# A change to a kernel

A Trainium2 kernel in raw Bass. Each change is traced through the code before it is run; then its result is given, and at the end why.

## The inputs

From the reference program:

~~~python
kernel_name = 'mk_conv_preact_d2_conv_nchw256_0340c3'
~~~

The reference program's inputs, by name, type and shape:

~~~text
x: float32 [8, 256, 128, 128]
L0_conv_w1: float32 [64, 256]
L0_conv_b1: float32 [64]
L0_conv_wd: float32 [64, 1, 3, 3]
L0_conv_bd: float32 [64]
L0_conv_w2: float32 [144, 64]
L0_conv_b2: float32 [144]
L1_conv_Wq: float32 [256, 256]
L1_conv_bq: float32 [256]
L1_conv_Wk: float32 [256, 256]
L1_conv_bk: float32 [256]
L1_conv_Wv: float32 [256, 256]
L1_conv_bv: float32 [256]
~~~

## The kernel

This version passes the check below. Parts that the changes do not touch are left out, as marked.

~~~python
from contextlib import ExitStack
import concourse.bass as bass
from concourse import mybir
F32 = mybir.dt.float32
BF16 = mybir.dt.bfloat16
FP16 = mybir.dt.float16
I32 = mybir.dt.int32
ALU = mybir.AluOpType
ACT = mybir.ActivationFunctionType
P = 128
IMAGES, CH, ROWS, COLS = 8, 256, 128, 128
HALVES = CH // P
PIX = ROWS * COLS
TAPS = 9
KW = 3
GROUPS = 16
GC = CH // GROUPS
CR = 64
NW = TAPS * GROUPS
BR = 4
NB = ROWS // BR
TAIL = 3
LOADS = ((NB - TAIL + 1) // 2, (NB - TAIL) // 2)
BP = BR * COLS
PADW = COLS + 2
RING = 8
ROWT = KW * CH
FILLS = BR * HALVES // 4
PAIRS = ROWS // 2
HEADS = 8
GN_EPS = 1e-5
KSUM_EPS = 1e-6
EXPONENT = 0x7F800000
TINY = 1e-30
W_RANGE = 512.0
BIAS_ROWS = 96
PARTS = 3
DEN_COLS = 32
def two_block_kernel(nc, x, w1t, b1, wd, bd, w2t, b2, wk, bk, wqv_in, bq, bv, ident_in, gmean_in, headmask_in, densel_in, partsel_in, headsel_in, out):
    x_v = x.rearrange("b (h p) r c -> b p h (r c)", p=P)
    out_v = out.rearrange("b (h p) r c -> b p h (r c)", p=P)
    with ExitStack() as ctx:
        def sb(name, shape, dt=F32):
            return ctx.enter_context(nc.sbuf_tensor(name, shape, dt))
        def sem(name):
            return ctx.enter_context(nc.semaphore(name))
        X = sb("X", [P, HALVES, PIX])
        w1_s = sb("w1_s", [P, HALVES, P])
        b1_s = sb("b1_s", [P, 1])
        wd_s = sb("wd_s", [P, TAPS])
        wdiag = sb("wdiag", [P, 2, KW, P])
        zero_row = sb("zero_row", [P, PADW])
        bd_s = sb("bd_s", [P, 1])
# ... lines 54 to 80 left out
        w_last = sb("w_last", [P, 2, GROUPS])
        y = sb("y", [P, 2, KW, PADW])
        y_last = sb("y_last", [CR, COLS])
        y2 = sb("y2", [P, 2, 2, COLS])
        place = sb("place", [P, 2 * KW * CH])
        sums = place[:, :].rearrange("p (s k c) -> p s k c", s=2, k=KW)
        wqv = place[:, 0:HALVES * 2 * CH].rearrange("p (h m) -> p h m", h=HALVES)
        arena = sb("arena", [P, RING * ROWT + 2 * TAPS * CH])
        xt = arena[:, 0:RING * ROWT]
        ring = xt.rearrange("p (r k c) -> p r k c", r=RING, k=KW)
        prod = arena[:, RING * ROWT:].rearrange("p (s k c) -> p s k c", s=2, k=TAPS)
        at = [0]
        def piece(n):
            at[0] += n
            return arena[:, at[0] - n:at[0]]
# ... lines 96 to 98 left out
        XO = CH + 1
# ... lines 100 to 108 left out
        part_rest = piece(CH)[0:1, :]
        part_mid = piece(CH)[0:1, :].bitcast(BF16)[:, 0:CH]
        fold_end = at[0]
        at[0] = RING * ROWT + 2 * TAPS * CH - HALVES * (P + DEN_COLS) - BR * HALVES * P // 2
        fold_start = at[0]
        assert fold_end <= fold_start
        kv_w = piece(HALVES * P).rearrange("p (h n) -> p h n", h=HALVES)
        den_w = piece(HALVES * DEN_COLS).rearrange("p (h n) -> p h n", h=HALVES)
        headsel = piece(BR * HALVES * P // 2).bitcast(BF16).rearrange("p (c h n) -> p c h n", c=BR, h=HALVES)
        assert at[0] <= RING * ROWT + 2 * TAPS * CH
        at[0] = 0
        q_act = piece(2 * HALVES * BP).rearrange("p (s h n) -> p s h n", s=2, h=HALVES)
        q_sb = piece(2 * HALVES * BP).rearrange("p (s h n) -> p s h n", s=2, h=HALVES)
        rden_wide = piece(HALVES * BP).rearrange("p (h n) -> p h n", h=HALVES)
        ratio = piece(HALVES * BP).rearrange("p (h n) -> p h n", h=HALVES)
        rden = piece(P)
        rden_rest = piece(P)
        rden_high = piece(P // 2).bitcast(BF16)
        rden_parts = piece(P // 2).bitcast(BF16)
        tail = piece(TAIL * HALVES * BP).rearrange("p (t h n) -> p t h n", t=TAIL, h=HALVES)
        assert at[0] <= fold_start
        ksum_eps = sb("ksum_eps", [P, HALVES])
        w_max = sb("w_max", [P, 1])
        w_pow = sb("w_pow", [1, 2])
        ps = ctx.enter_context(nc.psum_tensor("ps", [P, 8, 512], F32))
        XT_BANK, W_BANK, INV_BANK = 0, 4, 6
        Y_BANK, Y2_BANK = 3, 3
        KZ_BANK, KT_BANK, KX_BANK = 0, 2, 4
        QZ_BANK, NUM_BANK, DEN_BANK, WIDE_BANK = 0, 4, 6, (7, 6)
        GN_BANK, SHIFT_BANK = 2, 6
        FOLD_BANK = 6
        const_loaded = sem("const_loaded")
        sel_loaded = sem("sel_loaded")
        w_loaded = sem("w_loaded")
        x_loaded = [sem("x_loaded0"), sem("x_loaded1")]
        tail_loaded = sem("tail_loaded")
        x_placed = sem("x_placed")
        out_stored = [sem("out_stored0"), sem("out_stored1")]
        init_done = sem("init_done")
        gn_in = sem("gn_in")
        gn_mm = sem("gn_mm")
        gn_root = sem("gn_root")
        gn_ready = sem("gn_ready")
        xn_ready = sem("xn_ready")
        y_mm = sem("y_mm")
        y_halo = sem("y_halo")
        y_evac = sem("y_evac")
        y2_mm = sem("y2_mm")
        y2_evac = sem("y2_evac")
        xt_mm = sem("xt_mm")
        xt_evac = sem("xt_evac")
        ring_clear = sem("ring_clear")
        w_ready = sem("w_ready")
        w_last_ready = sem("w_last_ready")
        last_made = sem("last_made")
        mult_two = sem("mult_two")
        mult_done = sem("mult_done")
        sum_two = sem("sum_two")
        sum_done = sem("sum_done")
        last_used = sem("last_used")
        inv_ready = sem("inv_ready")
        x1_done = sem("x1_done")
        w_max_in = sem("w_max_in")
        w_max_mm = sem("w_max_mm")
        w_scaled = sem("w_scaled")
        shift_mm = sem("shift_mm")
        bias_ready = sem("bias_ready")
        xs_ready = sem("xs_ready")
        kz_mm = sem("kz_mm")
        kt_mm = sem("kt_mm")
        kl_ready = sem("kl_ready")
        kt_evac = sem("kt_evac")
        k_ready = sem("k_ready")
        kx_done = sem("kx_done")
        fold_in = sem("fold_in")
        fold_mm = sem("fold_mm")
        qz_mm = sem("qz_mm")
        ql_ready = sem("ql_ready")
        qz_read = sem("qz_read")
        q_relu_ready = sem("q_relu_ready")
        q_ready = sem("q_ready")
        den_mm = sem("den_mm")
        rden_ready = sem("rden_ready")
        num_mm = sem("num_mm")
        wide_mm = sem("wide_mm")
        wide_evac = sem("wide_evac")
        num_read = sem("num_read")
        out_ready = sem("out_ready")
        N_CONST = 15
        block = ctx.enter_context(nc.Block())
        def images(eng, image):
            with eng.Fori(0, IMAGES - 1) as i:
                image(i, False)
            image(IMAGES - 1, True)
        def block_steps(eng, step):
            for s in range(-2, 2):
                step(s, s % 2)
            with eng.Fori(1, NB // 2 - 2) as j:
                step(2 * j, 0)
                step(2 * j + 1, 1)
            for s in range(NB - 4, NB):
                step(s, s % 2)
        def ahead(s, n):
            return not isinstance(s, int) or 0 <= s + n < NB
        def first(s, n):
            return isinstance(s, int) and s < n
        @block.sync
        def _(sp):
            for dst, src in ((w1_s[:, :, :], w1t.rearrange("(h p) n -> p h n", p=P)), (b1_s[:, :], b1), (wd_s[:, :], wd),
                             (bd_s[:, :], bd), (w2_s[:, :], w2t), (b2_row[:, :], b2),
                             (bq_s[:, :], bq), (bv_row[:, :], bv), (wk_raw, wk.rearrange("(h p) n -> p h n", p=P)), (bk_row, bk),
                             (ident[:, :], ident_in), (gmean[:, :], gmean_in), (headmask[:, :], headmask_in),
                             (densel[:, :, :], densel_in), (partsel[:, :], partsel_in)):
                sp.dma_start(dst, src).then_inc(const_loaded, 16)
            def load(i, t, par):
                sp.dma_start(X[:, :, bass.ds(t * BP, BP)], x_v[i, :, :, bass.ds(t * BP, BP)]).then_inc(x_loaded[par], 16)
            load(0, 0, 0)
            load(0, 1, 1)
            with sp.Fori(1, LOADS[1]) as j:
                sp.wait_ge(x_loaded[0], 16 * j)
                load(0, 2 * j, 0)
                sp.wait_ge(x_loaded[1], 16 * j)
                load(0, 2 * j + 1, 1)
            sp.wait_ge(x_loaded[0], 16 * LOADS[1])
            load(0, NB - TAIL - 1, 0)
            for t in range(NB - TAIL, NB):
                sp.dma_start(X[:, :, bass.ds(t * BP, BP)], x_v[0, :, :, bass.ds(t * BP, BP)]).then_inc(x_placed, 16)
            def image(i, last):
                def store(t, par):
                    sp.wait_ge(out_ready, NB * i + t + 1)
                    sp.dma_start(out_v[i, :, :, bass.ds(t * BP, BP)], X[:, :, bass.ds(t * BP, BP)]).then_inc(out_stored[par], 16)
                def next_load(t_half, par):
                    if not last:
                        sp.wait_ge(out_stored[par], 16 * (NB // 2 * i + t_half + 1))
                        sp.wait_ge(x_loaded[par], 16 * (LOADS[par] * (i + 1) + t_half))
                        load(i + 1, 2 * t_half + par, par)
                sp.wait_ge(x1_done, PAIRS * (i + 1))
                sp.dma_start(wqv, wqv_in.rearrange("(h p) n -> p h n", p=P)).then_inc(w_loaded, 16)
                sp.wait_ge(gn_ready, 2 * i + 2)
                sp.dma_start(headsel, headsel_in).then_inc(sel_loaded, 16)
                store(0, 0)
                store(1, 1)
                next_load(0, 0)
                with sp.Fori(1, LOADS[1]) as j:
                    store(2 * j, 0)
                    next_load(j - 1, 1)
                    store(2 * j + 1, 1)
                    next_load(j, 0)
                store(NB - TAIL - 1, 0)
                next_load(LOADS[1] - 1, 1)
                store(NB - TAIL, 1)
                next_load(LOADS[0] - 1, 0)
                def place_tail(t):
                    if not last:
                        sp.wait_ge(out_stored[t % 2], 16 * (NB // 2 * i + t // 2 + 1))
                        sp.dma_start(X[:, :, t * BP:(t + 1) * BP], tail[:, t - (NB - TAIL), :, :]).then_inc(x_placed, 16)
                store(NB - 2, 0)
                if not last:
                    sp.wait_ge(tail_loaded, 16 * TAIL * (i + 1))
                place_tail(NB - 3)
                store(NB - 1, 1)
                place_tail(NB - 2)
                place_tail(NB - 1)
            images(sp, image)
            for par in range(2):
                sp.wait_ge(out_stored[par], 16 * (NB // 2) * IMAGES)
        @block.gpsimd
        def _(pool):
            def image(i, last):
                def add_products(s, par, r):
                    row = BR * s + r
                    pool.wait_ge(mult_two, ROWS * i + row + 1)
                    if not (first(s, 1) and r < 2):
                        pool.wait_ge(inv_ready, ROWS * i + row - 1)
                    nc.gpsimd.tensor_tensor(sums[:, r % 2, :, :], prod[:, r % 2, 0:KW, :], prod[:, r % 2, KW:2 * KW, :],
                                            ALU.add).then_inc(sum_two, 1)
                    pool.wait_ge(w_last_ready, ROWS * i + row + 1)
                    if not (first(s, 1) and r < 2):
                        pool.wait_ge(last_used, ROWS * i + row - 1)
                    if r % 2 == 1 and not (isinstance(s, int) and s == NB - 1 and r == BR - 1):
                        pool.wait_ge(xt_evac, FILLS * (NB * i + s) + r // 2 + 2)
                    if first(s, 1) and r == 0:
                        pool.wait_ge(xt_evac, FILLS * NB * i + 1)
                    slot = (BR * par + r + 1) % RING
                    nc.gpsimd.tensor_tensor(
                        prod[:, r % 2, TAPS - 1, :].rearrange("p (g c) -> p g c", c=GC),
                        w_last[:, r % 2, :].unsqueeze(2).to_broadcast([P, GROUPS, GC]),
                        ring[:, slot, KW - 1, :].rearrange("p (g c) -> p g c", c=GC), ALU.mult).then_inc(last_made, 1)
                    pool.wait_ge(mult_done, ROWS * i + row + 1)
                    pool.wait_ge(sum_two, ROWS * i + row + 1)
                    nc.gpsimd.tensor_tensor(sums[:, r % 2, 0, :], sums[:, r % 2, 0, :], prod[:, r % 2, 2 * KW, :],
                                            ALU.add).then_inc(sum_done, 1)
                def add_block(s, par):
                    for r in range(BR):
                        add_products(s, par, r)
                add_block(0, 0)
                add_block(1, 1)
                with pool.Fori(1, NB // 2 - 1) as j:
                    add_block(2 * j, 0)
                    add_block(2 * j + 1, 1)
                add_block(NB - 2, 0)
                add_block(NB - 1, 1)
                def add_output(t):
                    xa = X[:, :, bass.ds(t * BP, BP)]
                    pool.wait_ge(num_read, NB * i + t + 1)
                    nc.gpsimd.tensor_tensor(xa, ratio[:, :, :], xa, ALU.add).then_inc(out_ready, 1)
                def q_sum(t, par):
                    for h in range(HALVES):
                        pool.wait_ge(q_relu_ready, 2 * (NB * i + t) + h + 1)
                        pool.wait_ge(ql_ready, 2 * (NB * i + t) + h + 1)
                        nc.gpsimd.tensor_tensor(q_sb[:, par, h, :], q_sb[:, par, h, :], q_act[:, par, h, :],
                                                ALU.add).then_inc(q_ready, 1)
                q_sum(0, 0)
                q_sum(1, 1)
                with pool.Fori(1, NB // 2) as j:
                    add_output(2 * j - 2)
                    q_sum(2 * j, 0)
                    add_output(2 * j - 1)
                    q_sum(2 * j + 1, 1)
                add_output(NB - 2)
                add_output(NB - 1)
            images(pool, image)
        @block.scalar
        def _(act):
            def gn_guess(n):
                act.wait_ge(gn_in, 3 * n + 3)
                nc.scalar.activation(gn_ln[:, :], gn_var[:, :], ACT.Ln)
                act.drain()
                nc.scalar.activation(gn_r0[:, :], gn_ln[:, :], ACT.Exp, scale=-0.5).then_inc(gn_root, 1)
            def normalise(i, b, par):
                if not first(b, 2):
                    act.wait_ge(xt_mm, FILLS * (NB * i + b - 1))
                for h in range(HALVES):
                    ins = nc.scalar.activation(
                        xn[:, par, h, :, 1:1 + COLS],
                        X[:, h, bass.ds(b * BP, BP)].rearrange("p (r c) -> p r c", r=BR),
                        ACT.Identity, bias=gn_shift[:, h:h + 1], scale=gn_rstd[:, h:h + 1])
                ins.then_inc(xn_ready, 1)
            def y_out(i, b, par):
                act.wait_ge(y_mm, NB * i + b + 1)
                yp = ps[:, Y_BANK, 0:2 * COLS].rearrange("p (r c) -> p r c", r=2)
                def put(lo, dst, src):
                    return nc.scalar.activation(dst, src, ACT.Identity, bias=b1_s[lo:lo + CR, :])
                if first(b, 1):
                    nc.scalar.copy(y[0:CR, par, 0, :], zero_row[0:CR, :])
                else:
                    put(CR, y[CR:P, 1 - par, 2:3, 1:1 + COLS], yp[CR:P, 0:1, :]).then_inc(y_halo, 1)
                    nc.scalar.copy(y[0:CR, par, 0, 1:1 + COLS], y_last[:, :])
                put(CR, y[CR:P, par, 0:2, 1:1 + COLS], yp[CR:P, :, :])
                put(0, y[0:CR, par, 1:3, 1:1 + COLS], yp[0:CR, :, :])
                if not (isinstance(b, int) and b == 0):
                    act.drain()
                put(0, y_last[:, :], yp[0:CR, 1, :]).then_inc(y_evac, 1)
                if isinstance(b, int) and b == NB - 1:
                    nc.scalar.copy(y[CR:P, par, 2, :], zero_row[CR:P, :]).then_inc(y_halo, 1)
            def y2_out(i, b, par):
                act.wait_ge(y2_mm, NB * i + b + 1)
                nc.scalar.activation(y2[:, par, :, :], ps[:, Y2_BANK, 0:2 * COLS].rearrange("p (r c) -> p r c", r=2),
                                     ACT.Identity, bias=bd_s[:, :]).then_inc(y2_evac, 1)
            def xt_out(i, b, par, f):
                if not first(b, 2):
                    act.wait_ge(mult_done, ROWS * i + BR * b - 5 + 2 * f)
                if first(b, 1) and f == 0:
                    act.wait_ge(ring_clear, i + 1)
                act.wait_ge(xt_mm, FILLS * (NB * i + b) + f + 1)
                r = par * BR + 2 * f
                nc.scalar.copy(ring[:, r:r + 2, :, :].rearrange("p r k c -> p (r k c)"),
                               ps[:, XT_BANK:XT_BANK + 3, :].rearrange("p b n -> p (b n)")).then_inc(xt_evac, 1)
            def softplus_log(dst, z, scale=1.0, bias=0.0, z_read=None):
                ins = nc.scalar.activation(dst, z, ACT.Abs, scale=scale, bias=bias)
                if z_read is not None:
                    ins.then_inc(z_read, 1)
                act.drain()
                nc.scalar.activation(dst, dst, ACT.Exp, scale=-1.0)
                act.drain()
                return nc.scalar.activation(dst, dst, ACT.Ln, bias=1.0)
# ... lines 385 to 387 left out
            def image(i, last):
# ... lines 389 to 391 left out
                def step(s, par):
                    if isinstance(s, int) and s == 1:
                        act.wait_ge(x_placed, 16 * TAIL * (i + 1))
                    starts = isinstance(s, int) and s < 0
                    if ahead(s, 2):
                        y_out(i, s + 2, par)
                    if isinstance(s, int) and s == -2:
                        xt_out(i, 0, 0, 0)
                        xt_out(i, 0, 0, 1)
                    if ahead(s, 1):
# ... lines 402 to 404 left out
                        if not starts:
                            xt_out(i, s + 1, 1 - par, 1)
                    if ahead(s, 3) and not (isinstance(s, int) and s == -2):
                        normalise(i, s + 3, 1 - par)
                block_steps(act, step)
                gn_guess(2 * i + 1)
                def k_pair(u, par):
                    act.wait_ge(kz_mm, PAIRS * i + u + 1)
                    if not first(u, 2):
                        act.wait_ge(k_ready, PAIRS * i + u - 1)
                    softplus_log(k_act[:, par, :], ps[:, KZ_BANK + par, :], k_unscale[:, 1:2]).then_inc(kl_ready, 1)
                    act.wait_ge(kt_mm, PAIRS * i + u + 1)
                    if not first(u, 2):
                        act.wait_ge(kx_done, PAIRS * i + u - 1)
                    nc.scalar.copy(xt_sb[:, par, :, 0:CH], ps[:, KT_BANK + par, :].rearrange("p (t m) -> p t m", t=2)
                                   ).then_inc(kt_evac, 1)
# ... lines 421 to 425 left out
                def q_log(t, par):
                    for h in range(HALVES):
                        act.wait_ge(qz_mm, 2 * (NB * i + t) + h + 1)
                        softplus_log(q_act[:, par, h, :], ps[:, QZ_BANK + 2 * par + h, :],
                                     bias=q_bias[:, h:h + 1], z_read=qz_read).then_inc(ql_ready, 1)
                def wide_out(t):
                    for h in range(HALVES):
                        act.wait_ge(wide_mm, 2 * (NB * i + t) + h + 1)
                        if h == 0 and not first(t, 1):
                            act.wait_ge(num_read, NB * i + t)
                        nc.scalar.copy(rden_wide[:, h, :], ps[:, WIDE_BANK[h], :]).then_inc(wide_evac, 1)
# ... lines 437 to 455 left out
        def _(dve):
            def stat(t):
                for h in range(HALVES):
                    nc.vector.bn_stats(stats[:, h, bass.ds(t, 1), :], X[:, h, bass.ds(t * BP, BP)])
            def stat_loaded(n, t, t_half, par):
                dve.wait_ge(x_loaded[par], 16 * (LOADS[par] * n + t_half + 1))
                stat(t)
            def groupnorm_start():
                dve.drain()
                for h in range(HALVES):
                    ins = nc.vector.bn_aggr(mean_var[:, h, :], stats[:, h, :, :].rearrange("p t s -> p (t s)"))
                ins.then_inc(gn_in, 1)
            def groupnorm_end(n, meanwhile=None):
# ... lines 469 to 477 left out
                nc.vector.scalar_tensor_tensor(gn_var[:, :], ps[:, GN_BANK, 4:6], GN_EPS, gn_avg[:, :],
                                               ALU.add, ALU.add).then_inc(gn_in, 1)
                if meanwhile is not None:
                    meanwhile()
# ... lines 482 to 485 left out
                dve.drain()
                nc.vector.tensor_scalar(gn_t[:, :], gn_t[:, :], -0.5, 1.5, ALU.mult, ALU.add)
                dve.drain()
                nc.vector.tensor_tensor(gn_rstd[:, :], gn_r0[:, :], gn_t[:, :], ALU.mult)
                dve.drain()
                nc.vector.tensor_scalar(gn_neg[:, :], gn_mean[:, :], -1.0, None, ALU.mult)
                nc.vector.scalar_tensor_tensor(gn_shift[:, :], gn_mean[:, :], -1.0, gn_rstd[:, :],
                                               ALU.mult, ALU.mult).then_inc(gn_ready, 1)
            def in_parts(parts, row, n):
                dve.drain()
                nc.vector.tensor_copy(parts[0:1, 0:n], row)
                dve.drain()
                nc.vector.tensor_tensor(part_rest[:, 0:n], row, parts[0:1, 0:n], ALU.subtract)
                dve.drain()
                nc.vector.tensor_copy(part_mid[:, 0:n], part_rest[:, 0:n])
                dve.drain()
                nc.vector.tensor_copy(parts[32:33, 0:n], part_mid[:, 0:n])
                nc.vector.tensor_tensor(part_rest[:, 0:n], part_rest[:, 0:n], part_mid[:, 0:n], ALU.subtract)
                dve.drain()
                return nc.vector.tensor_copy(parts[64:65, 0:n], part_rest[:, 0:n])
            nc.vector.memset(y[:, :, :, :], 0.0)
            nc.vector.memset(wdiag[:, :, :, :], 0.0)
            nc.vector.memset(b2_parts[:, :], 0.0)
            nc.vector.memset(k_parts[:, :], 0.0)
            nc.vector.memset(one_row, 1.0)
            nc.vector.memset(ones_bf[:, :], 1.0)
            nc.vector.memset(zero_row[:, :], 0.0)
            nc.vector.memset(xn[:, :, :, :, 0:1], 0.0)
            nc.vector.memset(xn[:, :, :, :, PADW - 1:PADW], 0.0)
            dve.wait_ge(const_loaded, 16 * N_CONST)
            dve.drain()
            for half in range(2):
                lane = slice(half * CR, (half + 1) * CR)
                for e in range(2):
                    for o in range(2):
                        kh = 2 * e + half - o
                        if not 0 <= kh < KW:
                            continue
                        for kw in range(KW):
                            nc.vector.tensor_scalar(wdiag[lane, e, kw, o * CR:(o + 1) * CR], ident[lane, lane],
                                                    wd_s[lane, kh * KW + kw:kh * KW + kw + 1], None, ALU.mult)
            in_parts(b2_parts, b2_row[:, :], NW).then_inc(init_done, 1)
            nc.vector.tensor_reduce(w_max[:, :], wk_raw.rearrange("p h m -> p (h m)"), mybir.AxisListType.X, ALU.max,
                                    apply_absolute_value=True).then_inc(w_max_in, 1)
            dve.wait_ge(w_max_mm, 1)
            nc.vector.tensor_reduce(w_pow[:, 0:1], ps[0:1, GN_BANK, 0:P], mybir.AxisListType.X, ALU.max)
            dve.drain()
            nc.vector.tensor_scalar(w_pow[:, 0:1], w_pow[:, 0:1], TINY, None, ALU.max)
            dve.drain()
            nc.vector.tensor_scalar(w_pow[:, 0:1].bitcast(I32), w_pow[:, 0:1].bitcast(I32), EXPONENT, None, ALU.bitwise_and)
            dve.drain()
            nc.vector.tensor_scalar(w_pow[:, 1:2], w_pow[:, 0:1], 1.0 / W_RANGE, None, ALU.mult)
            dve.drain()
            nc.vector.reciprocal(w_pow[:, 0:1], w_pow[:, 1:2]).then_inc(w_max_in, 1)
            dve.wait_ge(w_max_mm, 2)
            nc.vector.tensor_copy(k_unscale[:, :], ps[:, GN_BANK, 0:2])
            dve.drain()
            nc.vector.tensor_scalar(wk_raw, wk_raw, k_unscale[:, 0:1], None, ALU.mult)
            nc.vector.tensor_scalar(bk_row, bk_row, k_unscale[0:1, 0:1], None, ALU.mult)
            dve.drain()
            nc.vector.tensor_copy(wk_parts[:, 0, :, :], wk_raw)
            dve.drain()
            nc.vector.tensor_tensor(wk_parts[:, 1, :, :], wk_raw, wk_parts[:, 0, :, :], ALU.subtract)
            in_parts(k_parts, bk_row, CH)
            with dve.Fori(0, LOADS[1]) as j:
                stat_loaded(0, 2 * j, j, 0)
                stat_loaded(0, 2 * j + 1, j, 1)
            stat_loaded(0, NB - TAIL - 1, LOADS[0] - 1, 0)
            dve.wait_ge(x_placed, 16 * TAIL)
            for t in range(NB - TAIL, NB):
                stat(t)
            groupnorm_start()
            groupnorm_end(0)
            def image(i, last):
                def products(s, par, r):
                    row = BR * s + r
                    dve.wait_ge(w_ready, ROWS * i + row + 1)
                    if not (first(s, 1) and r < 2):
                        dve.wait_ge(sum_done, ROWS * i + row - 1)
                    nc.vector.tensor_copy(w_last[:, r % 2, :], ps[:, W_BANK + r % 2, NW - GROUPS:NW]).then_inc(w_last_ready, 1)
                    def multiply(lo, hi, slot):
                        kws = min(hi - lo, KW)
                        places = ring[:, slot:slot + (hi - lo + KW - 1) // KW, 0:kws, :]
                        return nc.vector.tensor_tensor(
                            prod[:, r % 2, lo:hi, :].rearrange("p k (g c) -> p (k g) c", c=GC),
                            ps[:, W_BANK + r % 2, GROUPS * lo:GROUPS * hi].unsqueeze(2).to_broadcast(
                                [P, GROUPS * (hi - lo), GC]),
                            places.rearrange("p r k (g c) -> p (r k g) c", c=GC), ALU.mult)
                    if first(s, 1) and r == 0:
                        dve.wait_ge(xt_evac, FILLS * NB * i + 1)
                    above = (BR * par + r - 1) % RING
                    if above == RING - 1:
                        multiply(0, KW, above)
                        multiply(KW, 2 * KW, 0).then_inc(mult_two, 1)
                    else:
                        multiply(0, 2 * KW, above).then_inc(mult_two, 1)
                    if r % 2 == 1 and not (isinstance(s, int) and s == NB - 1 and r == BR - 1):
                        dve.wait_ge(xt_evac, FILLS * (NB * i + s) + r // 2 + 2)
                    if not (first(s, 1) and r < 2):
                        dve.wait_ge(last_used, ROWS * i + row - 1)
                    multiply(2 * KW, TAPS - 1, (BR * par + r + 1) % RING).then_inc(mult_done, 1)
                def add_rows(s, pair):
                    q = 2 * s + pair
                    dve.wait_ge(inv_ready, ROWS * i + 2 * q + 2)
                    xa = X[:, :, bass.ds(q * 2 * COLS, 2 * COLS)]
                    nc.vector.tensor_tensor(xa, ps[:, INV_BANK + pair, :].rearrange("p (h n) -> p h n", h=2), xa,
                                            ALU.add).then_inc(x1_done, 1)
                def step(s, par):
                    if not ahead(s, 0):
                        return
                    products(s, par, 0)
                    products(s, par, 1)
                    if not first(s, 1):
                        add_rows(s - 1, 1)
                    products(s, par, 2)
                    if isinstance(s, int) and s == NB - 1:
                        nc.vector.memset(xt[:, 0:ROWT], 0.0)
                        dve.drain()
                    products(s, par, 3)
                    if not first(s, 1):
                        dve.wait_ge(x1_done, PAIRS * i + 2 * s)
                        stat(s - 1)
                    add_rows(s, 0)
                nc.vector.memset(ring[:, RING - 1, :, :], 0.0).then_inc(ring_clear, 1)
                dve.drain()
                dve.wait_ge(x_placed, 16 * TAIL * (i + 1))
                block_steps(dve, step)
                add_rows(NB - 1, 1)
                dve.drain()
                stat(NB - 1)
                groupnorm_start()
                groupnorm_end(2 * i + 1)
                nc.vector.memset(xt_sb[:, :, :, CH:XO], 1.0)
                def split_x(u, par):
                    if not first(u, 2):
                        dve.wait_ge(kt_mm, PAIRS * i + u - 1)
                    for h in range(HALVES):
                        nc.vector.tensor_scalar(xs[:, par, h, :], X[:, h, bass.ds(u * 2 * COLS, 2 * COLS)],
                                                gn_rstd[:, h:h + 1], gn_shift[:, h:h + 1], ALU.mult, ALU.add)
                    dve.drain()
                    nc.vector.tensor_copy(x_parts[:, par, 0, :, :], xs[:, par, :, :])
                    dve.drain()
                    nc.vector.tensor_tensor(x_parts[:, par, 1, :, :], xs[:, par, :, :], x_parts[:, par, 0, :, :],
                                            ALU.subtract).then_inc(xs_ready, 1)
                def k_sum(u, par):
                    dve.wait_ge(kl_ready, PAIRS * i + u + 1)
                    if not first(u, 2):
                        dve.wait_ge(kx_done, PAIRS * i + u - 1)
                    k = k_sb[:, par, :, :].rearrange("p t m -> p (t m)")
                    nc.vector.tensor_scalar(k, ps[:, KZ_BANK + par, :], k_unscale[:, 1:2], 0.0, ALU.mult, ALU.max)
                    dve.drain()
                    nc.vector.tensor_tensor(k, k, k_act[:, par, :], ALU.add).then_inc(k_ready, 1)
                dve.drain()
                split_x(0, 0)
# ... lines 640 to 645 left out
                dve.wait_ge(shift_mm, i + 1)
                nc.vector.tensor_tensor(q_bias[:, :], ps[:, SHIFT_BANK, 0:HALVES], bq_s[:, :], ALU.add).then_inc(bias_ready, 1)
                with dve.Fori(1, PAIRS // 2) as j:
                    split_x(2 * j, 0)
# ... lines 650 to 657 left out
                dve.drain()
                nc.vector.tensor_scalar(ksum_eps[:, :], kx_sb[:, :, CH], KSUM_EPS, None, ALU.add)
                dve.drain()
                for h in range(HALVES):
# ... lines 662 to 669 left out
                def q_relu(t, par):
                    for h in range(HALVES):
                        dve.wait_ge(qz_read, 2 * (NB * i + t) + h + 1)
                        nc.vector.tensor_scalar(q_sb[:, par, h, :], ps[:, QZ_BANK + 2 * par + h, :], q_bias[:, h:h + 1], 0.0,
                                                ALU.add, ALU.max).then_inc(q_relu_ready, 1)
                def reciprocals(t):
                    dve.wait_ge(den_mm, NB * i + t + 1)
                    nc.vector.reciprocal(rden, ps[:, DEN_BANK, 0:P])
                    dve.drain()
                    nc.vector.tensor_copy(rden_high, rden)
                    dve.drain()
                    nc.vector.scalar_tensor_tensor(rden_rest, rden_high, partsel[:, 0:1], rden, ALU.mult, ALU.add)
                    dve.drain()
                    nc.vector.tensor_copy(rden_high, rden_rest)
                    dve.drain()
                    nc.vector.scalar_tensor_tensor(rden_parts, rden_high, partsel[:, 1:2], rden_rest,
                                                   ALU.mult, ALU.add).then_inc(rden_ready, 1)
                def output(t):
                    dve.wait_ge(num_mm, NB * i + t + 1)
                    dve.wait_ge(wide_evac, 2 * (NB * i + t + 1))
                    if not first(t, 1):
                        dve.wait_ge(out_ready, NB * i + t)
                    nc.vector.tensor_tensor(ratio[:, :, :], ps[:, NUM_BANK:NUM_BANK + 2, :], rden_wide[:, :, :],
                                            ALU.mult).then_inc(num_read, 1)
                LAG = 4
# ... lines 695 to 729 left out
        def _(pe):
            mm = nc.tensor.matmul
            def groupnorm(n):
                pe.wait_ge(gn_in, 3 * n + 1)
                mm(ps[:, GN_BANK, 0:4], gmean[:, :], mean_var[:, :, :].rearrange("p h s -> p (h s)"),
                   start=True, stop=True).then_inc(gn_mm, 1)
                pe.wait_ge(gn_in, 3 * n + 2)
                mm(ps[:, GN_BANK, 4:6], gmean[:, :], gn_dev[:, :], start=True, stop=True).then_inc(gn_mm, 1)
            pe.wait_ge(init_done, 1)
            pe.wait_ge(w_max_in, 1)
            mm(ps[0:1, GN_BANK, 0:P], w_max[:, :], ident[:, :], start=True, stop=True).then_inc(w_max_mm, 1)
            pe.wait_ge(w_max_in, 2)
            mm(ps[:, GN_BANK, 0:2], one_row, w_pow[:, :], start=True, stop=True).then_inc(w_max_mm, 1)
            groupnorm(0)
            def image(i, last):
                def y_of(b, par):
                    pe.wait_ge(xn_ready, NB * i + b + 1)
                    if not first(b, 1):
                        pe.wait_ge(y_evac, NB * i + b)
                    if not first(b, 2):
                        pe.wait_ge(y2_evac, NB * i + b - 1)
                    for h in range(HALVES):
                        for half in range(2):
                            lane = slice(half * CR, (half + 1) * CR)
                            ins = mm(ps[lane, Y_BANK, 0:2 * COLS].rearrange("p (r c) -> p r c", r=2), w1_s[:, h, lane],
                                     xn[:, par, h, 1 - half::2, 1:1 + COLS], start=(h == 0), stop=(h == HALVES - 1))
                    ins.then_inc(y_mm, 1)
                def fill(b, par, f):
                    if not (first(b, 1) and f == 0):
                        pe.wait_ge(xt_evac, FILLS * (NB * i + b) + f)
                    for c in range(2 * KW * HALVES):
                        r, kw, h = 2 * f + c // (KW * HALVES), c // HALVES % KW, c % HALVES
                        ins = mm(ps[:, XT_BANK + c // 4, c % 4 * P:(c % 4 + 1) * P], xn[:, par, h, r, kw:kw + COLS], ident[:, :],
                                 start=True, stop=True, is_transpose=True)
                    ins.then_inc(xt_mm, 1)
                def depthwise(b, par):
                    pe.wait_ge(y_halo, NB * i + b + 1)
                    pe.wait_ge(y_evac, NB * (i + 1) if isinstance(b, int) and b == NB - 1 else NB * i + b + 2)
                    if not first(b, 1):
                        pe.wait_ge(y2_evac, NB * i + b)
                    for e in range(2):
                        for kw in range(KW):
                            ins = mm(ps[:, Y2_BANK, 0:2 * COLS].rearrange("p (r c) -> p r c", r=2), wdiag[:, e, kw, :],
                                     y[:, par, e:e + 2, kw:kw + COLS], start=(e == 0 and kw == 0),
                                     stop=(e == 1 and kw == KW - 1))
                    ins.then_inc(y2_mm, 1)
                def weights(s, par, pair):
                    row = BR * s + 2 * pair
                    if pair == 0:
                        pe.wait_ge(y2_evac, NB * i + s + 1)
                    if not (first(s, 1) and pair == 0):
                        pe.wait_ge(mult_done, ROWS * i + row)
                    for r in range(2):
                        mm(ps[:, W_BANK + r, 0:NW], ones_bf[:, 0:P], b2_parts[:, :], start=True, stop=False)
                    for r in range(2):
                        lane = slice(r * CR, (r + 1) * CR)
                        mm(ps[:, W_BANK + r, 0:NW], y2[lane, par, pair, :], w2_s[lane, :],
                           start=False, stop=True).then_inc(w_ready, 1)
                def gather_last(s, par, r):
                    pe.wait_ge(last_made, ROWS * i + BR * s + r + 1)
                    if not first(s, 1) and r % 2 == 0:
                        pe.wait_ge(x1_done, PAIRS * i + 2 * s + r // 2 - 1)
                    pe.wait_ge(mult_done, ROWS * i + BR * s + r + 1)
                    for h in range(HALVES):
                        o = h * 256 + (r % 2) * P
                        for k in (TAPS - 2, TAPS - 1):
                            ins = mm(ps[:, INV_BANK + r // 2, o:o + P], prod[:, r % 2, k, h * P:(h + 1) * P], ident[:, :],
                                     start=(r % 2 == 0 and h == 0 and k == TAPS - 2), stop=False, is_transpose=True)
                    ins.then_inc(last_used, 1)
                def gather(s, par, r):
                    pe.wait_ge(sum_done, ROWS * i + BR * s + r + 1)
                    for h in range(HALVES):
                        o = h * 256 + (r % 2) * P
                        for k in range(KW):
                            ins = mm(ps[:, INV_BANK + r // 2, o:o + P], sums[:, r % 2, k, h * P:(h + 1) * P], ident[:, :],
                                     start=False, stop=(r % 2 == 1 and h == 1 and k == KW - 1), is_transpose=True)
                    ins.then_inc(inv_ready, 1)
                def step(s, par):
                    now, before, nxt, nxt2 = ahead(s, 0), ahead(s, -1), ahead(s, 1), ahead(s, 2)
                    if not now:
                        y_of(s + 2, par)
                        if s == -2:
                            for f in range(FILLS):
                                fill(0, 0, f)
                        else:
                            depthwise(0, 0)
                        return
                    weights(s, par, 0)
                    if before:
                        gather_last(s - 1, 1 - par, 2)
                        gather(s - 1, 1 - par, 2)
                        gather_last(s - 1, 1 - par, 3)
                        gather(s - 1, 1 - par, 3)
                    if nxt2:
                        y_of(s + 2, par)
                    if nxt:
                        fill(s + 1, 1 - par, 0)
                    weights(s, par, 1)
                    gather_last(s, par, 0)
                    gather(s, par, 0)
                    if nxt:
                        depthwise(s + 1, 1 - par)
                    gather_last(s, par, 1)
                    gather(s, par, 1)
                    if nxt:
                        fill(s + 1, 1 - par, 1)
                block_steps(pe, step)
                for r in (2, 3):
                    gather_last(NB - 1, 1, r)
                    gather(NB - 1, 1, r)
                groupnorm(2 * i + 1)
                def k_of(u, par):
                    pe.wait_ge(xs_ready, PAIRS * i + u + 1)
                    if not first(u, 2):
                        pe.wait_ge(k_ready, PAIRS * i + u - 1)
                    for t in range(2):
                        z = ps[:, KZ_BANK + par, t * CH:(t + 1) * CH]
                        mm(z, ones_bf[:, 0:P], k_parts[:, :], start=True, stop=False)
                        for h in range(HALVES):
                            for xp, wp in ((0, 0), (0, 1), (1, 0)):
                                ins = mm(z, x_parts[:, par, xp, h, t * P:(t + 1) * P], wk_parts[:, wp, h, :],
                                         start=False, stop=(h == 1 and xp == 1))
                    ins.then_inc(kz_mm, 1)
                    if not first(u, 2):
                        pe.wait_ge(kt_evac, PAIRS * i + u - 1)
                    for t in range(2):
                        for h in range(HALVES):
                            o = t * CH + h * P
                            ins = mm(ps[:, KT_BANK + par, o:o + P], xs[:, par, h, t * P:(t + 1) * P], ident[:, :],
                                     start=True, stop=True, is_transpose=True)
                    ins.then_inc(kt_mm, 1)
                def kx_add(u, par):
                    pe.wait_ge(k_ready, PAIRS * i + u + 1)
                    pe.wait_ge(kt_evac, PAIRS * i + u + 1)
                    for t in range(2):
                        for h in range(HALVES):
                            ins = mm(ps[:, KX_BANK + h, 0:XO], k_sb[:, par, t, h * P:(h + 1) * P], xt_sb[:, par, t, :],
                                     start=(first(u, 1) and t == 0), stop=(isinstance(u, int) and u == PAIRS - 1 and t == 1))
                    ins.then_inc(kx_done, 1)
                k_of(0, 0)
# ... lines 870 to 883 left out
                def q_of(t, par, h):
                    if not first(t, 2):
                        pe.wait_ge(q_ready, 2 * (NB * i + t) + h - 3)
                    z = ps[:, QZ_BANK + 2 * par + h, :]
                    for ih in range(HALVES):
                        ins = mm(z, wqv[:, ih, h * P:(h + 1) * P], X[:, ih, bass.ds(t * BP, BP)], start=(ih == 0), stop=(ih == 1))
                    ins.then_inc(qz_mm, 1)
                q_of(0, 0, 0)
                pe.wait_ge(fold_in, 3 * i + 1)
                for h in range(HALVES):
                    mm(ps[0:1, FOLD_BANK, h * P:(h + 1) * P], kx_sb[:, h, CH:XO], ident[:, :], start=True, stop=True)
                for ih in range(HALVES):
                    for h in range(HALVES):
                        o = ih * CH + h * P
                        ins = mm(ps[:, FOLD_BANK + 1, o:o + P], kx_sb[:, h, ih * P:(ih + 1) * P], ident[:, :],
                                 start=True, stop=True, is_transpose=True)
                ins.then_inc(fold_mm, 1)
                q_of(0, 0, 1)
                pe.wait_ge(fold_in, 3 * i + 2)
                for h in range(HALVES):
                    kv = ps[:, FOLD_BANK, h * P:(h + 1) * P]
                    for ih in range(HALVES):
                        mm(kv, kxt_sb[:, ih, h * P:(h + 1) * P], wqv[:, ih, CH + h * P:CH + (h + 1) * P],
                           start=(ih == 0), stop=False)
                    ins = mm(kv, ksum_row[:, h * P:(h + 1) * P], bv_row[:, h * P:(h + 1) * P],
                             start=False, stop=True)
                ins.then_inc(fold_mm, 1)
                pe.wait_ge(fold_in, 3 * i + 3)
                def denominators(t, par):
                    pe.wait_ge(q_ready, 2 * (NB * i + t) + 2)
                    if not first(t, 1):
                        pe.wait_ge(wide_evac, 2 * (NB * i + t))
                    for h in range(HALVES):
                        for c in range(BR):
                            ins = mm(ps[32 * c:32 * c + DEN_COLS, DEN_BANK, 0:P], den_w[:, h, :],
                                     q_sb[:, par, h, c * P:(c + 1) * P], start=(h == 0), stop=(h == 1),
                                     tile_position=(0, 32 * c))
                    ins.then_inc(den_mm, 1)
                def numerators(t, par):
                    if not first(t, 1):
                        pe.wait_ge(num_read, NB * i + t)
                    for h in range(HALVES):
                        ins = mm(ps[:, NUM_BANK + h, :], kv_w[:, h, :], q_sb[:, par, h, :], start=True, stop=True)
                    ins.then_inc(num_mm, 1)
                def widen(t):
                    pe.wait_ge(rden_ready, NB * i + t + 1)
                    for h in range(HALVES):
                        for c in range(BR):
                            ins = mm(ps[:, WIDE_BANK[h], c * P:(c + 1) * P], headsel[:, c, h, :], rden_parts[:, :],
                                     start=True, stop=True)
                        ins.then_inc(wide_mm, 1)
                def c_step(t, par, more):
                    if more:
                        q_of(t + 1, 1 - par, 0)
                    denominators(t, par)
                    if more:
                        q_of(t + 1, 1 - par, 1)
                    numerators(t, par)
                    widen(t)
                pe.wait_ge(sel_loaded, 16 * (i + 1))
                c_step(0, 0, True)
                c_step(1, 1, True)
                with pe.Fori(1, NB // 2 - 1) as j:
                    c_step(2 * j, 0, True)
                    c_step(2 * j + 1, 1, True)
                c_step(NB - 2, 0, True)
                c_step(NB - 1, 1, False)
                if not last:
                    groupnorm(2 * i + 2)
                    pe.wait_ge(num_read, NB * (i + 1))
            images(pe, image)
_OUT = "out_dram"
def kernel(**inputs):
# ... lines 957 to 960 left out
    w1t = a["L0_conv_w1"].T
    w2t = a["L0_conv_w2"].reshape(GROUPS, TAPS, CR).transpose(2, 1, 0).reshape(CR, NW)
    arrays = {
        "x": a["x"],
        "w1t": np.concatenate([w1t, w1t], axis=1),
        "b1": np.concatenate([a["L0_conv_b1"]] * 2).reshape(P, 1),
        "wd": np.concatenate([a["L0_conv_wd"].reshape(CR, TAPS)] * 2),
        "bd": np.concatenate([a["L0_conv_bd"]] * 2).reshape(P, 1),
        "w2t": np.concatenate([w2t, w2t]),
        "b2": a["L0_conv_b2"].reshape(GROUPS, TAPS).T.reshape(1, NW),
        "wk": a["L1_conv_Wk"].T,
        "bk": a["L1_conv_bk"].reshape(1, CH),
# ... lines 973 to 989 left out
    arrays = {f"{k}_in": np.ascontiguousarray(v) for k, v in arrays.items()}
    nc = bacc.Bacc("TRN2", target_bir_lowering=False, num_devices=1)
    args = [nc.dram_tensor(k, v.shape, mybir.dt.from_np(v.dtype), kind="ExternalInput").ap() for k, v in arrays.items()]
    args.append(nc.dram_tensor(_OUT, (IMAGES, CH, ROWS, COLS), F32, kind="ExternalOutput").ap())
# ... lines 994 to 997 left out
~~~

## The check

Each version is built for the chip and then run in the instruction-level simulator with its race detector on. The run must end, and the outputs must be finite and agree with the reference within bounds. A version can fail by a data race, a semaphore race, a deadlock, NaN or inf, wrong values, a read of memory that it has not written, or a refusal by the build. The simulator fills memory that was never written with NaN and refuses most reads of bytes that still belong to an earlier tile.

## Change 1, to the kernel above

~~~diff
--- before.py
+++ after.py
@@ -163,7 +163,6 @@
         last_made = sem("last_made")
         mult_two = sem("mult_two")
         mult_done = sem("mult_done")
-        sum_two = sem("sum_two")
         sum_done = sem("sum_done")
         last_used = sem("last_used")
         inv_ready = sem("inv_ready")
@@ -281,7 +280,7 @@
                     if not (first(s, 1) and r < 2):
                         pool.wait_ge(inv_ready, ROWS * i + row - 1)
                     nc.gpsimd.tensor_tensor(sums[:, r % 2, :, :], prod[:, r % 2, 0:KW, :], prod[:, r % 2, KW:2 * KW, :],
-                                            ALU.add).then_inc(sum_two, 1)
+                                            ALU.add).then_inc(sum_done, 1)
                     pool.wait_ge(w_last_ready, ROWS * i + row + 1)
                     if not (first(s, 1) and r < 2):
                         pool.wait_ge(last_used, ROWS * i + row - 1)
@@ -294,10 +293,6 @@
                         prod[:, r % 2, TAPS - 1, :].rearrange("p (g c) -> p g c", c=GC),
                         w_last[:, r % 2, :].unsqueeze(2).to_broadcast([P, GROUPS, GC]),
                         ring[:, slot, KW - 1, :].rearrange("p (g c) -> p g c", c=GC), ALU.mult).then_inc(last_made, 1)
-                    pool.wait_ge(mult_done, ROWS * i + row + 1)
-                    pool.wait_ge(sum_two, ROWS * i + row + 1)
-                    nc.gpsimd.tensor_tensor(sums[:, r % 2, 0, :], sums[:, r % 2, 0, :], prod[:, r % 2, 2 * KW, :],
-                                            ALU.add).then_inc(sum_done, 1)
                 def add_block(s, par):
                     for r in range(BR):
                         add_products(s, par, r)
@@ -792,9 +787,9 @@
                     pe.wait_ge(mult_done, ROWS * i + BR * s + r + 1)
                     for h in range(HALVES):
                         o = h * 256 + (r % 2) * P
-                        for k in (TAPS - 2, TAPS - 1):
+                        for k in range(2 * KW, TAPS):
                             ins = mm(ps[:, INV_BANK + r // 2, o:o + P], prod[:, r % 2, k, h * P:(h + 1) * P], ident[:, :],
-                                     start=(r % 2 == 0 and h == 0 and k == TAPS - 2), stop=False, is_transpose=True)
+                                     start=(r % 2 == 0 and h == 0 and k == 2 * KW), stop=False, is_transpose=True)
                     ins.then_inc(last_used, 1)
                 def gather(s, par, r):
                     pe.wait_ge(sum_done, ROWS * i + BR * s + r + 1)
~~~

### Trace

1. Hunks in order.
 - Semaphore `sum_two` is deleted.
 - On Pool, the add of `prod` planes 0:3 and 3:6 into `sums[:, r % 2]` now increments `sum_done`.
 - On Pool, the third instruction goes. It added plane 6 into `sums[:, r % 2, 0]`, and its waits on `mult_done` and `sum_two` go with it.
 - On PE, `gather_last` transposes planes 6, 7 and 8 instead of 7 and 8 into `INV_BANK + r // 2`. The start flag moves to plane 6.

2. Arithmetic. Before, the nine planes arrived as three sums (plane 6 folded into sum 0) plus planes 7 and 8. Now three sums hold planes 0 to 5, and PE adds 6, 7, 8. `range(2 * KW, TAPS)` is 6, 7, 8, so each tap is counted once. For r=0, h=0, k=6 alone has the start flag; for r=1 none has it. The first transpose clears the bank's bits and later ones overwrite where the bit is clear and add where it is set, as before. No tap is lost, and the operands stay fp32 in SBUF against `ident`.

3. Is plane 6 ready for PE? `multiply(2 * KW, TAPS - 1, ...)` writes planes 6 and 7 and increments `mult_done`. `gather_last` has `pe.wait_ge(mult_done, ROWS * i + BR * s + r + 1)`. Plane 8 is covered by `last_made`. That closes the read side.

4. Can DVE overwrite plane 6 too early? Row 2 rewrites parity 0 after `last_used >= 1`, which is incremented after row 0's last transpose of planes 6 to 8. Row 66 waits for 65, and row 127 for 126. Planes 0:6 are rewritten after `sum_done >= row - 1`; that count means row-2's sum has finished reading them. Both are ordered.

5. `sums` reuse: Pool waits `inv_ready >= row - 1` before writing parity r%2, so row-2's gather is finished. `gather` waits `sum_done >= row + 1`, which now reports all three planes complete. Nothing else writes `sums` in that phase. The single count per row is kept, so no wait runs short and no cycle appears.

6. Ring reuse by ACT: Pool's multiply for row R reads slot (R+1)%8. ACT refilling block b with f waits `mult_done >= 4b-5+2f`, i.e. row 4b-6+2f. That row's last DVE multiply waited `last_used >= 4b-7+2f`, so row 4b-8+2f's `gather_last` ran, which waited for its `last_made`. The Pool read of the slot is ordered without the removed instruction.

7. What else did the old `sum_done` protect? `w_last[:, r % 2, :]` is written by DVE straight after `dve.wait_ge(sum_done, ROWS * i + row - 1)`. Its reader is Pool's plane 8 multiply. Formerly `sum_done` for row R came from the instruction behind that multiply. Now it comes from the instruction in front of it. Is another edge present?
 - Row 2, image 0: DVE needs `w_ready >= 3` and `sum_done >= 1`. The latter fires when Pool's row 0 first add ends; Pool's row 0 multiply, reading `w_last[:, 0]`, may only then be starting.
 - `w_ready >= 3` comes from `weights(0, 0, 1)`, which waits `mult_done >= 2`. PE issues it before `gather_last(0, 0, 0)`, the first wait on `last_made >= 1`.
 - DVE's rows 0 and 1 skip the `last_used` wait because `first(s, 1) and r < 2`.
 So no chain leads from Pool's row 0 multiply to DVE's row 2 copy.

8. Middle rows, s=16. Row 66 writes parity 0, last read by row 64's multiply. DVE's row 65 waited `last_used >= 64`, covering row 63 only. `add_rows(15, 1)` waits `inv_ready >= 64`, again row 63. `weights(16, par, 1)` precedes `gather_last(16, par, 0)`. Row 67 needs row 65's multiply, while row 66's last product waited `last_used >= 65`, row 64. Row 64 needs row 62's, while row 63 waited `last_used >= 62`, row 61. The last row, 127, waits `sum_done >= 126`, and its predecessor reached only row 124's `last_used`. The row's own `last_used >= row - 1` wait, which would cover it, stands after the copy.

9. Severity: Pool's 256-element multiply usually follows its add quickly, while DVE has another row's products to do, so values may often survive. Still, ordering rests on speed alone. The engines run independently and synchronise only through semaphores, as the Trainium skill's architecture overview states.

10. Weighing: the planes, ring and sums close by steps 3 to 6. The write of `w_last` against Pool's read two rows earlier has no ordering, from row 2 onward. Wrong values would be only a consequence of it. The forecast is that the race detector reports a data race on `w_last`.

Verdict before the run: it fails with a data race (chance of passing: 8 in 100).

### Result

The version failed with a data race.

~~~text
RaceCondition: Single-core race (core 0)
WRITE(w_last) without proper synchronization with prior op READ(w_last) which is Pool instruction #7, but this WRITE is only synchronized with Pool instructions through #6.
Prior Instruction I-401 :  PL TensorTensor wait:S[xt_evac]>=R[Pool_tmp_398] out=[dt.float32@arena_set+8192:[[10752, 128], [1, 256]]] in=[dt.float32@w_last_set:[[32, 128], [1, 16], [0, 16]], dt.float32@arena_set+1280:[[10752, 128], [1, 256]]] op=AluOpType.mult  update:S[last_made]++1
Current Instruction I-2206 : DVE TensorCopy wait:S[sum_done]>=R[DVE_tmp_2177] out=[dt.float32@w_last_set:[[32, 128], [1, 16]]] in=[dt.float32@ps_set+2176:[[4096, 128], [1, 16]]]  update:S[w_last_ready]++1
~~~

## Trying a fix

Step 7 found it: Pool instruction #7 (I-401) is row 0's multiply reading `w_last`, #6 its first add, whose `sum_done` is all that DVE's I-2206 copy waits on. Step 8 extends it to later rows. The copy needs `last_made` from row - 2's multiply.

~~~diff
--- before.py
+++ after.py
@@ -558,4 +558,5 @@
                     if not (first(s, 1) and r < 2):
                         dve.wait_ge(sum_done, ROWS * i + row - 1)
+                        dve.wait_ge(last_made, ROWS * i + row - 1)
                     nc.vector.tensor_copy(w_last[:, r % 2, :], ps[:, W_BANK + r % 2, NW - GROUPS:NW]).then_inc(w_last_ready, 1)
                     def multiply(lo, hi, slot):
~~~

`last_made >= ROWS * i + row - 1` means that Pool's multiply of row - 2 has read `w_last`. That multiply needs only the copy of row - 2 and `last_used` and `xt_evac` counts that DVE's row - 2 already waited for, so no cycle should form. Rows 0 and 1 of a later image are ordered through `inv_ready`. The remaining risk is a second race hidden behind this one or in left-out lines. Chance of passing: 92 in 100.

The patched version passed the check.

The run confirms that one wait closes the race; the patched version was not run on a chip. It cures the fault and gives up none of the change. `sum_done` is not "all that" the copy waits on: `dve.wait_ge(w_ready, ROWS * i + row + 1)` precedes it. Nor does the multiply need "only" those counts: the add ahead of it waits for `mult_two` and, past rows 0 and 1, `inv_ready`. The `sum_done` wait already required that add.

## Why change 1 failed

The deciding rule, that engines synchronise only through semaphores, is from the Trainium skill's architecture overview. Before the change, `sum_done` came from the third Pool instruction, issued after the multiply, so its completion on all cores implied that the multiply had read `w_last`. A chip has the same hazard: DVE may overwrite weights that Pool is still reading. How often that would happen is not run.

The trace in hindsight. The forecast was right, and by the right cause. Step 7 decided it, by asking what else the old `sum_done` protected. Step 8's counts hold on recount: `last_used >= 64` covers row 63, and row 126's wait for 125 covers row 124. The patched version, with only one wait added, supports steps 2 to 6 on values, planes, `sums` and ring in the simulator. How often a chip would lose the values, step 9's doubt, stays open. Step 5's "Nothing else writes `sums`" and step 7's "no chain" could be read only from the printed lines, since lines 389 to 391 and 402 to 404 of the ACT block are left out; the race report bears step 7 out and the passing run agrees with step 5.

To carry over. When a semaphore increment moves to an earlier instruction on its queue, or the later instruction that carried it is removed, list every wait on it and check which reads and writes between the two places those waits also protected, including buffers the edit never names.
